# A change to a kernel

A Trainium2 kernel in raw Bass. Each change is traced through the code before it is run; then its result is given, and at the end why.

## The inputs

From the reference program:

~~~python
kernel_name = 'mk_conv_attn_hybrid_d4_conv_nhwc128_r2_65a61b'
~~~

The reference program's inputs, by name, type and shape:

~~~text
x: float32 [2, 32, 32, 64]
L0_conv_w_in: float32 [256, 64]
L0_conv_conv_w: float32 [128, 1, 3, 3]
L0_conv_conv_b: float32 [128]
L0_conv_x_proj_w: float32 [4, 40, 128]
L0_conv_dt_w: float32 [4, 128, 8]
L0_conv_dt_b: float32 [4, 128]
L0_conv_A_logs: float32 [512, 16]
L0_conv_Ds: float32 [512]
L0_conv_ln_w: float32 [128]
L0_conv_ln_b: float32 [128]
L0_conv_w_out: float32 [64, 128]
L1_conv_Wf: float32 [64, 64]
L1_conv_bf: float32 [64]
L1_conv_Wi: float32 [64, 64]
L1_conv_bi: float32 [64]
L1_conv_Wd: float32 [64, 64]
L1_conv_bd: float32 [64]
L1_conv_A_real: float32 [32, 7, 7]
L1_conv_A_imag: float32 [32, 7, 7]
L1_conv_B_real: float32 [32, 7, 7]
L1_conv_B_imag: float32 [32, 7, 7]
L2_attn_w_in: float32 [384, 64]
L2_attn_w_out: float32 [64, 128]
L2_attn_b_out: float32 [64]
L2_attn_ln_w: float32 [64]
L2_ffn_router_w: float32 [64, 8]
L2_ffn_router_b: float32 [8]
L2_ffn_expert_w: float32 [8, 64, 64]
L2_ffn_expert_b: float32 [8, 64]
L3_attn_v_matrix: float32 [4, 8, 1, 64, 64]
L3_attn_q_matrix: float32 [4, 8, 1, 64, 64]
L3_ffn_sigma: float32 [16]
L3_ffn_phi: float32 [2048, 16]
L3_ffn_M_u: float32 [4, 3, 64, 64]
L3_ffn_M_phi_plus: float32 [4, 16, 64, 64]
L3_ffn_M_phi_minus: float32 [4, 16, 64, 64]
L3_ffn_log_weights: float32 [4]
L3_ffn_gumbel: float32 [4]
~~~

## The kernel

This version passes the check below. Parts that the changes do not touch are left out, as marked.

~~~python
from contextlib import ExitStack
import numpy as np
import concourse.bass as bass
from concourse import mybir
F32 = mybir.dt.float32
F32R = mybir.dt.float32r
ALU = mybir.AluOpType
ACT = mybir.ActivationFunctionType
AX = mybir.AxisListType
ADD, SUB, MUL, MAX, MIN = ALU.add, ALU.subtract, ALU.mult, ALU.max, ALU.min
P = 128
B, H, W, C = 2, 32, 32, 64
L = H * W
HALF = L // 2
DI, NS, RANK = 128, 16, 8
DIRS = (1, 2, 3, 0)
ND = len(DIRS)
BLOCKS = ND * B
UNITS = BLOCKS * NS
# ... lines 20 to 26 left out
LAYERS, LH = 4, 8
KF = 16
# ... lines 29 to 34 left out
for _name, _n in (("ident", P), ("pair", P), ("pick", NS), ("low", 1), ("mean", P), ("center", P),
                  ("heads", P), ("split", P), ("merge", 4 * P), ("rank", E), ("sign", 1)):
# ... lines 37 to 40 left out
V_CONVB, V_D, V_LNW, V_LNB, V_BF, V_BI, V_BD, V_BOUT, NVEC = 0, 1, 5, 6, 7, 9, 11, 13, 14
# ... lines 42 to 51 left out
def wait(engine, sem, value):
    if isinstance(value, int) and value <= 0:
        return
    engine.wait_ge(sem, value)
def program(nc, x_cm, consts, vec, rows, w_in, conv_w, w_dt, w_bc, par, w_out, w_gate, ab, dft,
            w_qv, w_k, w_attn, w_router, w_expert, b_expert, v_t, q_t, phi, sigma, m_phi, m_u, out):
    with ExitStack() as ctx:
# ... lines 59 to 61 left out
        def sig(name):
            if name not in sems:
                sems[name] = ctx.enter_context(nc.semaphore(name))
            return sems[name]
# ... lines 66 to 76 left out
        ps = ctx.enter_context(nc.psum_tensor("ps", [P, 8, HALF], F32))
        def banks(a, n=2):
            return ps[:, a:a + n, :].rearrange("p a n -> p (a n)")
# ... lines 80 to 88 left out
        ident = con("ident")
        sel = sb("sel", [P, NS, P], F32R)
        PAD, FRONT, STACKED = 34 * 34, 22 * DI, 2 * HALF
        stack = sb("stack", [P, max(B * PAD + FRONT + STACKED, 8 * TOE)], F32R)
# ... lines 93 to 99 stand in the diff
        def take(n):
            a = cut[0]
            cut[0] += n
            assert cut[0] <= AREA, cut
            return area[:, a:a + n]
        xc = take(B * L).rearrange("p (b n) -> p b n", b=B)
        delta = take(2 * L).rearrange("p (s n) -> p s n", s=2)
        u_in = take(2 * L).rearrange("p (s n) -> p s n", s=2)
# ... lines 108 to 113 stand in the diff
        dft_sb = take(2 * L).rearrange("p (r n) -> p r n", r=2)
        ab_sb = take(P)[0:2 * KK].rearrange("p (f m) -> p f m", f=2)
        w_z = take(ND * P).rearrange("p (k m) -> p k m", k=ND)
        rows_high = take(HALF)
        w_rows = take(ND * 64).rearrange("p (k a m) -> p k a m", k=ND, a=2)
        spec = take(2 * L).rearrange("p (r n) -> p r n", r=4)
        ai2, bi2 = (take(L).rearrange("p (r n) -> p r n", r=2) for _ in range(2))
        size2, rstd = take(L), take(L)
        scaled_out = c_sb[:, 0, :]
        x_norm = prod[:, 0, :]
        mags, scales = y_first, squares
        rows_raw, rows_mask = tok[:, 0:4, :].rearrange("p j n -> p (j n)"), tok[:, 4:8, :].rearrange("p j n -> p (j n)")
        high = lambda t: t.bitcast(F32R)
        def c_raw(n):
            return rows_raw if n else y_first[:, 0:HALF]
        w_dt_sb = c_sb[0:RANK, 0, :].rearrange("p (a k m) -> p a k m", a=2, k=ND)
        w_front = state[:, 0:2, :].rearrange("p s n -> p (s n)")[:, 0:11 * DI]
        w_taps, w_in_sb = w_front[:, 0:9 * DI], w_front[:, 9 * DI:]
        convw_b = state[:, 2:4, :].rearrange("p s n -> p (s n)")[:, 0:9 * DI]
        cut[0] = 0
        xn1, sp_f, sp_i, sp_r, sp_a, sp_x, sp_d, sp_o, sp_v, sp_m, sp_n, sp_s = (take(L) for _ in range(12))
        cut[0] = 0
# ... lines 136 to 143 left out
        cut[0] = 0
        v_tok, q_e, q_t_sb, k_e, k_tok = (take(2 * L) for _ in range(5))
        cut[0] = tail
# ... lines 147 to 155 left out
        cut[0] = KF * TOE + 4 * L
# ... lines 157 to 163 left out
        cut[0] = later
# ... lines 165 to 168 left out
        cut[0] = tail
        fin = ln_c
        z_gate = sb("z_gate", [P, B, L])
        u_t = z_gate[:].rearrange("p b n -> p (b n)")[:, 0:2 * (HALF + 1)].rearrange("p (t n) -> p t n", t=2)
        w_gate_sb = sb("w_gate_sb", [P, 3, 2, 64])
        par_sb = sb("par_sb", [P, ND, 17])
        floors = sb("floors", [P, ND, NS])
# ... lines 176 to 183 left out
        front_hl = spare[:, B * PAD:B * PAD + FRONT].rearrange("p (s n) -> p s n", s=2)
        b_rows = spare[0:64, B * PAD + FRONT:B * PAD + FRONT + STACKED].rearrange("p (s n) -> p s n", s=2)
        xn_hl = sel[:].rearrange("p i m -> p (i m)").rearrange("p (s n) -> p s n", s=2)
        toep_hl = [t.rearrange("p (a s n) -> p a s n", a=2, s=2) for t in (
# ... lines 188 to 194 stand in the diff
                count[0] += 1
                ins.then_inc(sem, 1)
                if hold:
                    engine.wait_ge(sem, count[0])
            return link
        def block_of(u):
            n, i = divmod(u, NS)
            b, k = divmod(n, ND)
            return n, b, k, i
        def half(ap, h):
            return ap[:, h * HALF:(h + 1) * HALF]
        def c_landed(engine, u):
            engine.wait_ge(sig(f"c_in_{u % COPIES}"), 16 * (u // COPIES + 1))
        def scan_order(t, k):
            if k == 3:
                return t
            if k == 1:
                return t[:, ::-1]
            turned = t.rearrange("p (h w) -> p w h", h=H)
            return turned if k == 0 else turned[:, ::-1, ::-1]
        def part(view, k, h):
            return half(view, h) if k % 2 else view[:, 16 * h:16 * h + 16, :]
        def lines(t, k):
            return t if k % 2 else t.rearrange("p (w h) -> p w h", w=W)
# ... lines 219 to 239 stand in the diff
            return t[:, 0:HALF], t[:, HALF:L]
        tau, det = halves(sp_d)
        tau2, det2 = halves(sp_o)
        gap, lam2 = halves(sp_x)
# ... lines 244 to 251 left out
        def recurrence(dve, link):
# ... lines 253 to 255 left out
            def both(t):
                return t.unsqueeze(1).broadcast_to([P, 2, HALF])
# ... lines 258 to 319 left out
        def norm_dve(dve, link, n, src, dst):
            for u in range(UN):
                ins = dve.bn_stats(bn[:, u, :], units(src)[:, u, :])
# ... lines 323 to 330 left out
            dve.tensor_tensor(units(dst), units(ln_c), over(st_rstd, C), MUL).then_inc(sig("normed"), 1)
        def norm_act(act, link, n):
            act.wait_ge(sig("norm_var"), n)
            link(act.activation(st_rstd, st_var, ACT.Ln, bias=eps5[:], scale=1.0 / C))
            act.activation(st_rstd, st_rstd, ACT.Exp, scale=-0.5).then_inc(sig("norm_rstd"), 1)
        def filtered(engine, p, g):
            s, t = divmod(g, 2)
            wait(engine, sig("convolved"), 4 * p + g + 1)
            if g == 0:
                wait(engine, sig("mixed"), 2 * p)
            b = 0 if engine is nc.scalar else 1
            dst = filt[64 * s:64 * s + 64, :, b, t * HALF:(t + 1) * HALF].rearrange("p a (y n) -> p y a n", y=2)
            src = ps[64 * b:64 * b + 64, 2 + 2 * (g % 2):4 + 2 * (g % 2), :].rearrange("p y (a n) -> p y a n", a=2)
            if b == 0:
                engine.activation(dst, src, ACT.Copy).then_inc(sig("filtered_0"), 1)
            else:
                engine.tensor_copy(dst, src).then_inc(sig("filtered_1"), 1)
# ... lines 348 to 358 left out
        def copy_g(engine, l, copy, src):
# ... lines 360 to 363 left out
            for row in range(2):
                at = slice(64 * row, 64 * row + 64)
                copy(g_two[at, b, at], src[own, own], *extra)
            copy(g_sb[own, own], src[own, own], *extra).then_inc(sig(f"g_ready_{b}"), 1)
        def back(engine):
            engine.wait_ge(sig("mixed"), KF)
            h = 0 if engine is nc.scalar else 1
            dst = y_back[:, h * HALF:(h + 1) * HALF].rearrange("p (g n) -> p g n", n=P)[:, :, ::-1]
            src = ps[:, h, :].rearrange("p (g n) -> p g n", n=P)
            if h == 0:
                engine.activation(dst, src, ACT.Copy).then_inc(sig("back_0"), 1)
            else:
                engine.tensor_copy(dst, src).then_inc(sig("back_1"), 1)
        block = ctx.enter_context(nc.Block())
        @block.sync
        def _(sp):
            def load(name, dst, src):
                sp.dma_start(dst, src).then_inc(sig(name), 16)
# ... lines 382 to 384 left out
            load("conv_w_in", convw_b, conv_w.broadcast_to([P, 9 * DI]))
# ... lines 386 to 390 left out
            load("rows_in", rowb[:], rows.broadcast_to([P, NROW]))
# ... lines 392 to 396 left out
            load("out_gate_in", dft_sb[0:2 * KK, :, :], dft)
            sp.wait_ge(*after("phi_scaled"))
            sp.dma_start(phi_dram.ap(), phi_sb).then_inc(sig("phi_out"), 16)
# ... lines 400 to 419 stand in the diff
            load("linear_weights_in", v_sb, v_t)
            load("linear_weights_in", q_sb, q_t)
            sp.wait_ge(sig("dve_recurred"), 1)
# ... lines 423 to 428 left out
            sp.wait_ge(sig("m_added"), 4)
            load("ar_in", ar_in, m_u)
            sp.wait_ge(*after("attn_done"))
            sp.wait_ge(sig("phi_out"), 16)
            for odd, cols in ((0, HALF), (1, HALF + 1)):
                src = bass.AP(phi_dram, 640 * odd + 1 - odd, [[1, P], [2 * 640, KF], [1, cols]])
                sp.dma_start(toep[:, :, odd * HALF:odd * HALF + cols], src).then_inc(sig("toep_in"), 16)
            for h in range(2):
                sp.wait_ge(sig("out_ready"), h + 1)
                sp.dma_start(out[:, h * HALF:(h + 1) * HALF], fin[:, h * HALF:(h + 1) * HALF]).then_inc(sig("stored"), 16)
            sp.wait_ge(sig("stored"), 32)
        @block.gpsimd
        def _(pool):
# ... lines 442 to 448 left out
            pool.tensor_tensor(w_taps.rearrange("p (t d) -> p t d", t=9), w_in_sb[:, 0:DI].unsqueeze(1).broadcast_to([P, 9, DI]),
                               convw_b.rearrange("p (t d) -> p t d", t=9), MUL).then_inc(reach("taps_ready"), 1)
            pool.wait_ge(sig("pair_in"), 16)
            pool.tensor_copy(sel[:], con("pick").unsqueeze(2).broadcast_to([P, NS, P])).then_inc(reach("sel_ready"), 1)
# ... lines 453 to 457 left out
            def weigh(u):
                pool.wait_ge(sig("scanned"), u + 1)
                c_landed(pool, u)
                wait(pool, sig("summed"), u - PRODS + 1)
# ... lines 462 to 495 stand in the diff
            for u in range(UNITS - 1):
# ... lines 497 to 522 stand in the diff
                    signed(bi2, 3)
                elif (n, i) == (4, 14):
                    pool.wait_ge(sig("y_copied"), 1)
                    pool.tensor_tensor(y_first, y_first, z_gate[:, 0, :], MUL).then_inc(sig("first_gated"), 1)
            for n, u in enumerate(range(1, UN, 2)):
# ... lines 528 to 554 left out
        def _(act):
# ... lines 556 to 560 left out
            act.activation(small[:, 5:6], small[:, 4:5], ACT.Exp, scale=-0.5).then_inc(sig("gn_rstd"), 1)
            act.wait_ge(sig("gn_out"), 1)
            for b in range(B):
                own = slice(64 * b, 64 * b + 64)
                act.activation(pads[b][own, 1:33, 1:33], x_norm[own].rearrange("p (h w) -> p h w", h=H),
                               ACT.Copy).then_inc(sig("x_high"), 1)
            act.wait_ge(*after("taps_ready"))
            act.activation(front_hl[:, 0, :], w_front, ACT.Copy).then_inc(sig("front_high"), 1)
            act.wait_ge(sig("w_dt_done"), 1)
            act.activation(w_z, ps[:, 6, :].rearrange("p (k m) -> p k m", k=ND),
                           ACT.Copy).then_inc(sig("w_dt_ready"), 1)
            act.wait_ge(sig("par_min"), 1)
            act.activation(par_sb[:, :, 0:16], par_sb[:, :, 0:16], ACT.Exp).then_inc(sig("par_exp"), 1)
            act.wait_ge(*after("pick_logits"))
            act.activation(small[:, 40:44], small[:, 36:40], ACT.Exp, bias=small[:, 45:46]).then_inc(reach("pick_exp"), 1)
            def soft(n, step):
                b, k = divmod(n, ND)
                if step == "z":
                    wait(act, sig("delta_ready"), n)
                    act.wait_ge(sig("z_done"), n + 1)
                    bias = par_sb[:, k, 16:17]
                    act.activation(ta, banks(BANK["z", n]), ACT.Abs, bias=bias).then_inc(sig("abs_ready"), 1)
                    act.activation(tz, banks(BANK["z", n]), ACT.Relu, bias=bias).then_inc(sig("relu_ready"), 1)
                elif step == "exp":
                    act.wait_ge(sig("abs_ready"), n + 1)
                    act.activation(te, ta, ACT.Exp, scale=-1.0).then_inc(sig("exp_ready"), 1)
                elif step == "one_plus":
                    act.wait_ge(sig("exp_ready"), n + 1)
                    act.activation(tw, te, ACT.Identity, bias=1.0).then_inc(sig("w_ready"), 1)
                elif step == "log":
                    act.wait_ge(sig("w_ready"), n + 1)
                    act.activation(ta, tw, ACT.Ln).then_inc(sig("log_ready"), 1)
                elif step == "rest":
                    act.wait_ge(sig("log_ready"), n + 1)
                    act.activation(tw, tw, ACT.Identity, bias=1.0, scale=-1.0).then_inc(sig("rest_ready"), 1)
            def rows_round(n):
# ... lines 597 to 603 stand in the diff
                else:
                    act.activation(c_raw(0)[64:128], src[64:128], ACT.Copy)
                act.activation(high(rows_high[0:64]), src[0:64], ACT.Copy).then_inc(sig("rows_rounded"), 1)
            def rows_masked(n):
                act.wait_ge(sig("rows_rounded"), n + 1)
                act.activation(rows_mask[0:64], rows_high[0:64], ACT.Copy, scale=con("low")[0:64]).then_inc(sig("rows_masked"), 1)
            def make_decay(u):
# ... lines 611 to 618 stand in the diff
                act.activation(xc[:, b, :], banks((0, 6)[b]), ACT.Silu,
                               bias=vecs[:, V_CONVB:V_CONVB + 1]).then_inc(sig("xc_ready"), 1)
            act.wait_ge(sig("par_neg"), 1)
            act.preload_act_table_set("silu_and_others")
# ... lines 623 to 625 left out
            for step in ("z", "exp", "one_plus", "log", "rest"):
                soft(0, step)
            rows_round(0)
            for u in range(DECAYS):
                make_decay(u)
            def gate_out(b):
                act.wait_ge(sig("gate_done"), b + 1)
                act.activation(z_gate[:, b, :], banks(BANK["gate", b]), ACT.Silu).then_inc(sig("z_ready"), 1)
            def spec_step(step):
                mag, scale, scale_b = half(mags, 0), half(scales, 0), half(scales, 1)
                if step == 0:
                    act.wait_ge(sig("spec_done"), 1)
# ... lines 638 to 663 stand in the diff
                    ins = act.activation(scaled[:, i, :], ident, ACT.Copy, scale=small[:, 56 + i:57 + i])
                ins.then_inc(sig("scaled_set"), 1)
            def first_image(step):
                if step == 0:
                    act.wait_ge(sig("summed"), UNITS // 2)
                    act.activation(y_first, banks(6), ACT.Copy)
                    act.activation(squares, banks(6), ACT.Square).then_inc(sig("y_copied"), 1)
                elif step == 1:
                    act.wait_ge(sig("var_done"), 1)
                    act.wait_ge(sig("skip_added"), 1)
                    act.activation(rstd[0:64], banks(BANK["var", 0])[0:64], ACT.Ln, bias=eps5[0:64]).then_inc(sig("var_logged"), 1)
                    act.wait_ge(sig("var_logged"), 1)
                    act.activation(rstd[0:64], rstd[0:64], ACT.Exp, scale=-0.5).then_inc(sig("first_rstd"), 1)
            def serve(kind, i):
                if kind == "z":
                    soft(i, "z")
# ... lines 680 to 685 stand in the diff
                    act.wait_ge(sig("skip_done"), 1)
                    act.activation(rstd, banks(BANK["skip", 0]), ACT.Copy).then_inc(sig("skip_copied"), 1)
                else:
                    first_image(1)
# ... lines 690 to 694 left out
            act.wait_ge(sig("phi_out"), 16)
            for u in range(UNITS):
                n, i = divmod(u, NS)
                if u + DECAYS < UNITS:
# ... lines 699 to 708 stand in the diff
                    act.wait_ge(sig("out_gate_in"), 64)
                    act.activation(w_out_w[:], w_out_sb[:], ACT.Copy, scale=vecs[:, V_LNW:V_LNW + 1])
                    act.activation(w_out_b[:], w_out_sb[:], ACT.Copy,
                                   scale=vecs[:, V_LNB:V_LNB + 1]).then_inc(sig("out_scaled"), 1)
                elif (n, i) == (2, 8):
                    spec_step(2)
                elif (n, i) == (2, 13):
# ... lines 716 to 727 stand in the diff
            for h in range(2):
                act.wait_ge(sig("y_var"), h + 1)
                own = half(rstd, h)[64:128]
                link(act.activation(own, ps[64:128, VAR_AT + h, :], ACT.Ln, bias=eps5[64:128]))
                act.activation(own, own, ACT.Exp, scale=-0.5).then_inc(sig("y_rstd"), 1)
            act.wait_ge(sig("gn_var"), 2)
            link(act.activation(small[:, 4:5], small[:, 3:4], ACT.Ln, bias=eps5[:]))
            act.activation(small[:, 5:6], small[:, 4:5], ACT.Exp, scale=-0.5).then_inc(sig("gn_rstd"), 1)
# ... lines 736 to 738 left out
            for r in range(2):
                bias = vecs[:, V_BD + r:V_BD + r + 1]
                ins = act.activation(pairs(sp_a)[:, r, :], ps[:, 4 + r, :], ACT.Abs, bias=bias)
            ins.then_inc(sig("gates_out"), 1)
            act.wait_ge(sig("gates_out"), 1)
            link(act.activation(sp_a, sp_a, ACT.Exp, scale=-1.0))
            act.activation(sp_a, sp_a, ACT.Ln, bias=1.0).then_inc(sig("gates_out"), 1)
            act.preload_act_table_set("sigmoid_and_others")
            for g, (dst, col) in enumerate(((sp_f, None), (sp_i, V_BI))):
                act.wait_ge(sig("gates_done"), 3 + g)
                for r in range(2):
                    bias = small[:, 26 + r:27 + r] if col is None else vecs[:, col + r:col + r + 1]
                    ins = act.activation(pairs(dst)[:, r, :], ps[:, 2 * g + r, :], ACT.Sigmoid, bias=bias)
                ins.then_inc(sig("gates_out"), 1)
            act.preload_act_table_set("natural_log_exp_and_others")
            def span_out(i):
                act.wait_ge(sig("m_summed"), i + 1)
                act.activation(w_seg.rearrange("p k (g e) -> p k g e", g=4)[:, :, 3 - i, :],
                               banks(6).rearrange("p (k e) -> p k e", k=KF), ACT.Copy).then_inc(sig("m_added"), 1)
            act.wait_ge(sig("trace_set"), 1)
            act.activation(sp_o, sp_d, ACT.Square).then_inc(sig("trace_sq"), 1)
# ... lines 760 to 765 left out
            act.activation(det2, det, ACT.Square).then_inc(sig("fourth_sq"), 1)
# ... lines 767 to 769 left out
            act.activation(r8_sq, r8, ACT.Square).then_inc(sig("eighth_sq"), 1)
            span_out(2)
            span_out(3)
            def to_tokens(n, dst, first=2):
                for h in range(2):
                    act.wait_ge(sig("turned"), 2 * n - 1 + h)
                    act.activation(dst[:, h * HALF:(h + 1) * HALF], ps[:, first + h, :],
                                   ACT.Copy).then_inc(sig("turned_out"), 1)
# ... lines 778 to 783 left out
            def v_and_q(h):
                act.wait_ge(sig("qv_done"), h + 1)
                act.activation(v_tok[:, h * L:(h + 1) * L], banks(2), ACT.Copy).then_inc(sig("v_out"), 1)
                act.wait_ge(sig("q_shifted"), h + 1)
                act.activation(q_e[:, h * L:(h + 1) * L], q_e[:, h * L:(h + 1) * L], ACT.Exp).then_inc(sig("q_exp"), 1)
            v_and_q(0)
            act.wait_ge(*after("k_turned"))
            act.activation(k_tok, ps[:, 4:8, :].rearrange("p a n -> p (a n)"), ACT.Copy).then_inc(reach("k_tok_ready"), 1)
            v_and_q(1)
            for h in range(2):
                act.wait_ge(sig("q_turned"), h + 1)
                act.activation(q_t_sb[:, h * L:(h + 1) * L], banks(2 * h), ACT.Copy).then_inc(sig("q_t_ready"), 1)
            for h in range(2):
                act.wait_ge(sig("attended"), h + 1)
                act.activation(xn[:, h * HALF:(h + 1) * HALF], ps[:, 6 + h, :], ACT.Identity,
                               bias=vecs[:, V_BOUT:V_BOUT + 1]).then_inc(sig("attended_out"), 1)
# ... lines 800 to 803 left out
            act.activation(gates[:, 0:P], gates[:, 0:P], ACT.Exp).then_inc(reach("r_exp"), 1)
            act.wait_ge(*after("g_turned"))
            act.activation(gates[:, 5 * P:6 * P], ps[:, 3, 0:P], ACT.Copy).then_inc(reach("g_t_ready"), 1)
# ... lines 807 to 810 left out
            for l in range(LAYERS):
                act.wait_ge(sig("t_done"), l + 1)
                act.activation(t_sb, ps[:, 3, :], ACT.Copy).then_inc(sig("t_out"), 1)
                act.wait_ge(sig("wt_done"), l + 1)
                act.activation(wt_sb, ps[:, 6, 0:P], ACT.Copy).then_inc(sig("wt_out"), 1)
                if l == 0:
                    act.wait_ge(sig("ar_in"), 16)
                    for i in range(4):
                        act.activation(ar_in[:, i, :], ar_in[:, i, :], ACT.Copy,
                                       scale=small[:, 56 + i:57 + i]).then_inc(sig("ar_weighted"), 1)
# ... lines 821 to 823 left out
            act.activation(wt_sb, ps[:, 6, 0:P], ACT.Copy).then_inc(reach("w_out_ready"), 1)
            def toep_high(k, parity, a):
                if not isinstance(k, int) or k >= 4:
                    act.wait_ge(sig("convolved"), 2 * (k - a) - 4)
                act.activation(toep_hl[parity][:, a, 0:1, :], toep[:, bass.ds(k, 1), :],
                               ACT.Copy).then_inc(sig("toep_high"), 1)
# ... lines 830 to 834 left out
            act.activation(xn_hl[:, 0, :], xn, ACT.Copy).then_inc(sig("xn_high"), 1)
            act.wait_ge(sig("turned"), 10)
            for t in range(2):
                act.activation(u_t[:, t, 1:HALF + 1].rearrange("p (q n) -> p q n", q=4),
                               banks(0).rearrange("p (q t n) -> p t q n", q=4, t=2)[:, t, :, ::-1],
                               ACT.Copy).then_inc(sig("u_t_ready"), 1)
# ... lines 841 to 843 left out
        def _(dve):
# ... lines 845 to 871 left out
            dve.tensor_scalar(floors[:], rates, STEP_MIN, None, MUL).then_inc(sig("par_neg"), 1)
# ... lines 873 to 892 left out
            link(dve.tensor_tensor(small[:, 56:60], hard, probs, ADD))
            dve.tensor_scalar(small[:, 60:64], small[:, 56:60], con("sign"), None, MUL).then_inc(reach("picked"), 1)
            dve.tensor_scalar(skip_w[:], con("center"), small[:, 24:25], None, MUL).then_inc(sig("skip_w_ready"), 1)
            def drive_unit(u):
# ... lines 897 to 910 stand in the diff
            dve.wait_ge(sig("relu_added"), 1)
            dve.wait_ge(sig("log_ready"), 1)
            dve.wait_ge(sig("rest_ready"), 1)
            dve.tensor_tensor(tz, tz, tw, ADD).then_inc(sig("rest_added"), 1)
            dve.wait_ge(sig("rest_added"), 1)
            dve.tensor_tensor(lines(delta[:, 0, :], 0), scan_order(tz, 0), scan_order(ta, 0),
                              ADD).then_inc(sig("delta_ready"), 1)
            dve.wait_ge(sig("rows_rounded"), 1)
            dve.scalar_tensor_tensor(b_rows[:, 0, :], rows_high[0:64], con("low")[0:64], ps[0:64, BANK["rows", 0], :],
                                     MUL, ADD).then_inc(sig("rows_ready"), 1)
            dve.wait_ge(sig("delta_ready"), 1)
            dve.tensor_tensor(lines(u_in[:, 0, :], 0), lines(delta[:, 0, :], 0),
                              scan_order(xc[:, 0, :], 0), MUL).then_inc(sig("u_ready"), 1)
# ... lines 924 to 933 stand in the diff
            dve.wait_ge(sig("summed"), UNITS - PRODS)
            for h in range(2):
                dve.tensor_tensor(half(prod[:, (UNITS - 1) % PRODS, :], h), half(state[:, (UNITS - 1) % STATES, :], h),
                                  half(c_sb[:, (UNITS - 1) % COPIES, :], h), MUL).then_inc(sig("weighed_last"), 1)
            for h in range(2):
                dve.wait_ge(sig("y_squared"), h + 1)
                dve.tensor_tensor(half(tz, h), ps[:, 6 + h, :], half(z_gate[:, 1, :], h), MUL).then_inc(sig("y_gated"), 1)
            dve.wait_ge(sig("first_rstd"), 1)
            dve.wait_ge(sig("skip_added"), 1)
            for h in range(2):
                dve.wait_ge(sig("y_rstd"), h + 1)
                dve.wait_ge(sig("l0_half"), h + 1)
                link(dve.tensor_tensor(half(scaled_out, h), ps[:, OUT_AT + h, :], half(rstd, h), MUL))
                link(dve.tensor_tensor(half(x_res[:], h), half(x_res[:], h), half(scaled_out, h), ADD))
            group_norm(x_res, 2)
            dve.tensor_scalar(xn1, x_res[:], small[:, 20:21], small[:, 5:6], SUB, MUL).then_inc(sig("gn_out"), 1)
# ... lines 950 to 956 stand in the diff
            quarters = lambda t: t.rearrange("p (q n t) -> p q n t", q=4, t=2)
            dve.tensor_tensor(quarters(xn_t)[:, :, ::-1, :], quarters(x_res[:]), quarters(banks(0)),
                              ADD).then_inc(reach("x2_ready"), 1)
# ... lines 960 to 964 left out
            q_banks = banks(0).rearrange("p (u h d) -> p u h d", u=8, h=HEADS)
            def q_half(h):
                st = small[:, 136 + 32 * h:168 + 32 * h]
                rep = st.rearrange("p (u h) -> p u h", u=8).unsqueeze(3).broadcast_to([P, 8, HEADS, DH])
# ... lines 969 to 1019 left out
            for u in range(UN):
# ... lines 1021 to 1025 left out
                dve.tensor_tensor(prods[u % 4].rearrange("p (e c) -> p e c", e=E),
                                  ps[:, 4 + u % 4, :].rearrange("p (e c) -> p e c", e=E),
                                  g2[:, u, :].unsqueeze(2).broadcast_to([P, E, C]), MUL).then_inc(sig("weighted"), 1)
# ... lines 1029 to 1043 left out
            for l in range(LAYERS):
                dve.wait_ge(sig("s_done"), l + 1)
                wait(dve, sig("wt_done"), l)
                for b in range(B):
                    r = slice(64 * b, 64 * b + 64)
                    ins = dve.scalar_tensor_tensor(is_sb[r, r], ps[r, 4, r], 1.0 / (L * LH), con("ident")[r, r],
                                                   MUL, ADD)
                ins.then_inc(sig("is_ready"), 1)
# ... lines 1052 to 1055 left out
            def toep_low(k, parity, a):
                dve.wait_ge(sig("toep_high"), k + 1)
                rows = toep_hl[parity]
                dve.tensor_tensor(rows[:, a, 1:2, :], toep[:, bass.ds(k, 1), :],
                                  rows[:, a, 0:1, :].bitcast(F32), SUB).then_inc(sig("toep_low"), 1)
# ... lines 1061 to 1075 left out
        def _(pe):
# ... lines 1077 to 1095 left out
            def gate(b):
                if b == 0:
                    pe.wait_ge(sig("relu_ready"), 1)
# ... lines 1099 to 1111 left out
            def project_rows(n):
                b, k = divmod(n, ND)
                for what in range(2):
                    for h in range(2):
                        at = 32 * (2 * what + h)
                        mm = pe.matmul(ps[at:at + 32, BANK["rows", n], :], w_rows[:, k, what, :],
                                       part(scan_order(xc[:, b, :], k), k, h), start=True, stop=True)
                mm.then_inc(sig("rows_done"), 1)
            def slot_free(at):
                kind, i = slots[at - 3]
                pe.wait_ge(sig(FREED[kind]), i + 1)
            def spread_b(u):
                n, b, k, i = block_of(u)
                if i == 0:
                    pe.wait_ge(sig("rows_ready"), n + 1)
                for h in range(2):
                    at = 32 * h
# ... lines 1129 to 1134 stand in the diff
                    if b == 0:
                        pe.wait_ge(sig("z_ready"), 2)
                        pe.wait_ge(sig("skip_w_ready"), 1)
                    else:
                        pe.wait_ge(sig("y_copied"), 1)
                    for h in range(2):
                        pe.matmul(ps[:, 6 + h, :], skip_w[:], half(xc[:, b, :], h), start=True, stop=False,
                                  skip_group_check=True)
                if u < UNITS - 1:
                    pe.wait_ge(sig("weighed"), u + 1)
                for h in range(2):
                    if u == UNITS - 1:
                        pe.wait_ge(sig("weighed_last"), h + 1)
                    mm = pe.matmul(ps[:, 6 + h, :], con("center"), half(prod[:, u % PRODS, :], h),
                                   start=False, stop=(u % (UNITS // 2) == UNITS // 2 - 1), skip_group_check=True)
                    if u == UNITS - 1:
                        mm.then_inc(sig("y_done"), 1)
                if u < UNITS - 1:
# ... lines 1153 to 1198 left out
            gate(0)
            pe.wait_ge(sig("consts_in"), 16)
            scanned, done = -1, 0
            for at in range(3, len(slots)):
                kind, i = slots[at]
                if (kind, i) == ("b", 4):
                    gate(1)
# ... lines 1206 to 1216 stand in the diff
            pe.wait_ge(sig("scanned"), UNITS - 1)
            pe.wait_ge(sig("first_gated"), 1)
            for h in range(2):
                project_out(0, h, y_first)
            for u in range(done, UNITS):
                sum_state(u)
            for h in range(2):
                pe.wait_ge(sig("y_squared"), h + 1)
                pe.matmul(ps[64:128, VAR_AT + h, :], con("mean")[:, 0:64], half(squares, h),
                          start=True, stop=True).then_inc(sig("y_var"), 1)
                pe.wait_ge(sig("y_gated"), h + 1)
                project_out(1, h, tz)
            pair_mean(2)
            pe.wait_ge(sig("gn_out"), 2)
            for bank, lhs in ((6, split), (4, w_gate_sb[:, 2]), (0, w_gate_sb[:, 0]), (2, w_gate_sb[:, 1])):
                for r in range(2):
                    for h in range(2):
                        mm = pe.matmul(ps[64 * h:64 * h + 64, bank + r, :], lhs[:, r, :], half(xn1, h),
# ... lines 1235 to 1239 left out
            for i in range(4):
                wait(pe, sig("m_added"), i)
# ... lines 1242 to 1318 left out
            for u in range(UN):
                if u == 4:
                    pe.wait_ge(*after("gates_ready"))
                    pe.transpose(ps[:, 3, 0:P], gates[:, P:2 * P], ident).then_inc(reach("g_turned"), 1)
# ... lines 1323 to 1337 left out
            for l in range(LAYERS):
# ... lines 1339 to 1352 left out
                wait(pe, sig("wt_out"), l)
                pe.matmul(ps[:, 6, 0:P], is_sb, wt_sb if l else ident, start=True, stop=True).then_inc(sig("wt_done"), 1)
# ... lines 1355 to 1358 left out
            pe.transpose(ps[:, 6, 0:P], wt_sb, ident).then_inc(reach("w_turned"), 1)
# ... lines 1360 to 1367 left out
            def convolve(p, parity, g):
# ... lines 1369 to 1371 left out
                for b in range(B):
                    wait(pe, sig(f"filtered_{b}"), 4 * p + g - 1)
                first = 0 if s == 0 else HALF + t
                for q in range(4):
                    j = 2 * q + (t ^ s)
                    for i, (x_part, row_part) in enumerate(((0, 0), (0, 1), (1, 0))):
                        for y in range(q // 2, 2):
                            at = max(q, 2 * y)
# ... lines 1380 to 1420 left out
            for g in (3, 2, 1, 0):
                lo, hi = SPANS[g]
                bank, at = lo // 256, lo % 256
# ... lines 1424 to 1439 left out
def constants():
# ... lines 1441 to 1454 left out
    for r in range(2):
        part("split")[:, r * 64:(r + 1) * 64] = p[:, None] == (q // 32 * 64 + r * 32 + q % 32)[None, :]
        for h in range(2):
            at = part("merge")[64 * h:64 * h + 64, (2 * h + r) * P:(2 * h + r + 1) * P]
            at[:] = (q // 32 * 64 + r * 32 + q % 32)[:, None] == p[None, :]
    k, t = np.arange(KK), np.arange(L)
    at = (12 + k[:, None] // 7) * (t[None, :] // W) + (12 + k[:, None] % 7) * (t[None, :] % W)
# ... lines 1462 to 1464 left out
def layouts(i):
# ... lines 1466 to 1484 left out
    rows = np.concatenate([i["L2_attn_ln_w"], i["L2_ffn_router_b"],
# ... lines 1486 to 1537 left out
~~~

## The check

Each version is built for the chip and then run in the instruction-level simulator with its race detector on. The run must end, and the outputs must be finite and agree with the reference within bounds. A version can fail by a data race, a semaphore race, a deadlock, NaN or inf, wrong values, a read of memory that it has not written, or a refusal by the build. The simulator fills memory that was never written with NaN and refuses most reads of bytes that still belong to an earlier tile.

## Change 1, to the kernel above

~~~diff
--- before.py
+++ after.py
@@ -93,7 +93,7 @@
         merge = con("merge").rearrange("p (h r m) -> p h r m", h=2, r=2)
         split = con("split").rearrange("p (r m) -> p r m", r=2)
         AREA = 36 * L - 640
-        DECAYS, STATES, PRODS, COPIES = 4, 4, 3, 3
+        DECAYS, STATES, PRODS, COPIES = 3, 4, 3, 3
         LAG = 2
         area = sb("area", [P, AREA])
         cut = [0]
@@ -108,6 +108,7 @@
         decay = take(DECAYS * L).rearrange("p (s n) -> p s n", s=DECAYS)
         state = take(STATES * L).rearrange("p (s n) -> p s n", s=STATES)
         prod = take(PRODS * L).rearrange("p (s n) -> p s n", s=PRODS)
+        aid = take(L)
         c_sb = take(COPIES * L).rearrange("p (s n) -> p s n", s=COPIES)
         y_first, squares = take(L), take(L)
         tz, ta, te, tw = take(L), take(L), take(L), take(L)
@@ -188,7 +189,7 @@
             spare[:, 0:4 * TOE], spare[:, 4 * TOE:8 * TOE])]
         sig_sb = sb("sig_sb", [2 * KF, 4])
         phi_dram = nc.dram_tensor("phi_scaled", [2 * KF, 640], F32)
-        c_dram = nc.dram_tensor("c_rows", [BLOCKS, NS, L], F32)
+        c_dram = nc.dram_tensor("c_rows", [BLOCKS, 2, NS, L], F32)
         def chainer(engine, sem):
             count = [0]
             def link(ins, hold=True):
@@ -219,21 +220,26 @@
         EXTRA = {1: ("spec", 0), 2: ("spec", 1), 3: ("skip", 0), 5: ("var", 0)}
         JOB_BEFORE = {2: ("gate", 0)}
         for _n in range(BLOCKS - 1):
-            JOB_BEFORE[NS * _n + 5] = ("z", _n + 1)
-            JOB_BEFORE[NS * _n + 9] = ("rows", _n + 1)
+            _first = NS * _n + (5 if _n == 0 else 3)
+            JOB_BEFORE[_first] = ("z", _n + 1)
+            JOB_BEFORE[_first + 3] = ("rows", _n + 1)
+            JOB_BEFORE[_first + 6] = ("soft", _n + 1)
             if _n in EXTRA:
                 JOB_BEFORE[NS * _n + 13] = EXTRA[_n]
+        AIDED = [NS * _n + _i for _n in range(1, BLOCKS) for _i in ((1, 7, 12) if _n < BLOCKS - 1 else (1, 5, 9, 12))]
         slots = []
         for _u in range(UNITS):
             if _u in JOB_BEFORE:
                 slots.append(JOB_BEFORE[_u])
-            slots.append(("b", _u))
+            slots.append(("a" if _u in AIDED else "b", _u))
         BANK = {turn: 2 * (at % 3) for at, turn in enumerate(slots)}
         BANK["z", 0], BANK["rows", 0], BANK["gate", 1] = 4, 2, 6
-        FREED = {"z": "relu_ready", "b": "scanned", "rows": "rows_rounded", "gate": "z_ready", "spec": "spec_out",
+        FREED = {"z": "relu_ready", "b": "scanned", "a": "scanned", "soft": "delta_ready", "rows": "rows_rounded", "gate": "z_ready", "spec": "spec_out",
                  "skip": "skip_copied", "var": "var_logged"}
         SERVED = {u - 3: turn for u, turn in JOB_BEFORE.items() if u > 2}
         OUT_AT, VAR_AT = BANK["b", UNITS - 3], BANK["b", UNITS - 2]
+        def own_drives(u):
+            return u - sum(v < u for v in AIDED)
         def drive_pair(u):
             return banks(BANK["b", u])
         def halves(t):
@@ -400,20 +406,30 @@
             def c_rows_out(n):
                 sp.wait_ge(sig("rows_rounded"), n + 1)
                 src = c_raw(n)
-                for h in range(2):
-                    at = 64 + 32 * h
-                    sp.dma_start(c_dram.ap()[n, :, h * HALF:(h + 1) * HALF],
-                                 src[at:at + NS, :]).then_inc(sig("c_rows_out"), 16)
+                for what in ((0, 1) if n else (1,)):
+                    for h in range(2):
+                        at = 64 * what + 32 * h
+                        sp.dma_start(c_dram.ap()[n, what, :, h * HALF:(h + 1) * HALF],
+                                     src[at:at + NS, :]).then_inc(sig("c_rows_out"), 16)
+            def b_row_in(v):
+                at = AIDED.index(v)
+                if at:
+                    sp.wait_ge(sig("scanned"), AIDED[at - 1] + 1)
+                n, i = divmod(v, NS)
+                sp.wait_ge(sig("c_rows_out"), 32 + 64 * n)
+                sp.dma_start(aid, c_dram.ap()[n, 0, i:i + 1, :].broadcast_to([P, L])).then_inc(sig("b_in"), 16)
             c_rows_out(0)
             for u in range(UNITS):
                 n, i = divmod(u, NS)
                 if i == 0:
-                    sp.wait_ge(sig("c_rows_out"), 32 * (n + 1))
+                    sp.wait_ge(sig("c_rows_out"), 32 + 64 * n)
                 wait(sp, sig("weighed"), u - COPIES + 1)
                 sp.dma_start(c_sb[:, u % COPIES, :],
-                             c_dram.ap()[n, i:i + 1, :].broadcast_to([P, L])).then_inc(sig(f"c_in_{u % COPIES}"), 16)
+                             c_dram.ap()[n, 1, i:i + 1, :].broadcast_to([P, L])).then_inc(sig(f"c_in_{u % COPIES}"), 16)
                 if i == 10 and n < BLOCKS - 1:
                     c_rows_out(n + 1)
+                if u + 3 in AIDED:
+                    b_row_in(u + 3)
             sp.wait_ge(sig("l0_half"), 2)
             for i in range(4):
                 load("m_in", m_in[i], m_phi[:, i])
@@ -462,34 +478,24 @@
                 k = block_of(u)[2]
                 pool.tensor_tensor(scan_order(prod[:, u % PRODS, :], k), lines(state[:, u % STATES, :], k),
                                    lines(c_sb[:, u % COPIES, :], k), MUL).then_inc(sig("weighed"), 1)
-            def soft_sum(n, step):
-                if step == 0:
-                    pool.wait_ge(sig("exp_ready"), n + 1)
-                    pool.tensor_tensor(tz, tz, te, ADD).then_inc(sig("relu_added"), 1)
-                elif step == 1:
-                    pool.wait_ge(sig("relu_added"), n + 1)
-                    pool.wait_ge(sig("rest_ready"), n + 1)
-                    pool.tensor_tensor(tz, tz, tw, ADD).then_inc(sig("rest_added"), 1)
-                elif step == 2:
-                    pool.wait_ge(sig("rest_added"), n + 1)
-                    pool.wait_ge(sig("log_ready"), n + 1)
-                    wait(pool, sig("decayed"), NS * (n - 1))
-                    k = n % ND
-                    pool.tensor_tensor(lines(delta[:, n % 2, :], k), scan_order(tz, k), scan_order(ta, k),
-                                       ADD).then_inc(sig("delta_ready"), 1)
-                else:
-                    b, k = divmod(n, ND)
-                    pool.wait_ge(sig("delta_ready"), n + 1)
-                    wait(pool, sig("driven"), NS * (n - 1))
-                    pool.tensor_tensor(lines(u_in[:, n % 2, :], k), lines(delta[:, n % 2, :], k),
-                                       scan_order(xc[:, b, :], k), MUL).then_inc(sig("u_ready"), 1)
+            def soft_sum(n):
+                b, k = divmod(n, ND)
+                pool.wait_ge(sig("delta_ready"), n + 1)
+                wait(pool, sig("driven"), own_drives(NS * (n - 1)))
+                pool.tensor_tensor(lines(u_in[:, n % 2, :], k), lines(delta[:, n % 2, :], k),
+                                   scan_order(xc[:, b, :], k), MUL).then_inc(sig("u_ready"), 1)
+            def aid_drive(v):
+                n, at = v // NS, AIDED.index(v)
+                pool.wait_ge(sig("u_ready"), n + 1)
+                pool.wait_ge(sig("b_in"), 16 * (at + 1))
+                pool.tensor_tensor(aid, aid, u_in[:, n % 2, :], MUL).then_inc(sig("pool_driven"), 1)
             def split_rows(n):
                 pool.wait_ge(sig("rows_masked"), n)
-                wait(pool, sig("b_spread"), NS * (n - 1))
+                wait(pool, sig("b_spread"), own_drives(NS * (n - 1)))
                 pool.tensor_tensor(b_rows[:, n % 2, :], rows_raw[0:64], rows_mask[0:64], ADD).then_inc(sig("rows_ready"), 1)
-            def pair_sum(t, made, name):
-                pool.wait_ge(sig(made), 1)
-                pool.tensor_tensor(t[:, 0:HALF], t[:, 0:HALF], t[:, HALF:L], ADD).then_inc(sig(name), 1)
+            def pair_sum(t, made):
+                pool.wait_ge(sig("spec_act"), made)
+                pool.tensor_tensor(t[:, 0:HALF], t[:, 0:HALF], t[:, HALF:L], ADD).then_inc(sig("spec_pool"), 1)
             def signed(dst, r):
                 pool.tensor_scalar(dst[:, 0, :], spec[:, r, :], -1.0, None, MUL)
                 pool.tensor_copy(dst[:, 1, :], spec[:, r, :]).then_inc(sig("signed"), 1)
@@ -497,26 +503,28 @@
                 n, i = divmod(u, NS)
                 weigh(u)
                 if n < BLOCKS - 1:
-                    if i in (4, 6, 8, 10):
-                        soft_sum(n + 1, (i - 4) // 2)
-                    elif i == 9:
+                    if i == (12 if n == 0 else 10):
+                        soft_sum(n + 1)
+                    elif i == (8 if n == 0 else 6):
                         split_rows(n + 1)
+                if u + 3 in AIDED:
+                    aid_drive(u + 3)
                 if (n, i) == (1, 14):
-                    pair_sum(mags, "spec_sq", "mag_sq")
+                    pair_sum(mags, 1)
                 elif (n, i) == (3, 1):
-                    pair_sum(scales, "scale_logs", "scale_sum")
+                    pair_sum(scales, 2)
                 elif (n, i) == (3, 12):
-                    pool.wait_ge(sig("scale_exp"), 1)
+                    pool.wait_ge(sig("spec_act"), 3)
                     for r in range(2):
                         ins = pool.tensor_tensor(spec[:, r, :], half(scales, 0), spec[:, r, :], MUL)
-                    ins.then_inc(sig("spec_ready"), 1)
+                    ins.then_inc(sig("spec_pool"), 1)
                 elif (n, i) == (3, 14):
                     pool.wait_ge(sig("skip_copied"), 1)
                     pool.tensor_tensor(x_res[:], x_res[:], rstd, ADD).then_inc(sig("skip_added"), 1)
                 elif (n, i) == (4, 12):
-                    pair_sum(size2, "size_sq", "size_ready")
+                    pair_sum(size2, 4)
                 elif (n, i) == (5, 12):
-                    pool.wait_ge(sig("spec_ready"), 1)
+                    pool.wait_ge(sig("spec_pool"), 3)
                     signed(ai2, 1)
                 elif (n, i) == (5, 14):
                     pool.wait_ge(sig("spec_out"), 2)
@@ -597,7 +605,7 @@
                 act.wait_ge(sig("rows_done"), n + 1)
                 wait(act, sig("rows_ready"), n)
                 if n:
-                    wait(act, sig("c_rows_out"), 32 * n)
+                    wait(act, sig("c_rows_out"), 64 * n - 32)
                 src = ps[:, BANK["rows", n], :]
                 if n:
                     act.activation(rows_raw, src, ACT.Copy)
@@ -611,8 +619,14 @@
                 n, b, k, i = block_of(u)
                 if i == 0:
                     act.wait_ge(sig("delta_ready"), n + 1)
-                wait(act, sig("scanned"), u - DECAYS + 1)
-                act.activation(decay[:, u % DECAYS, :], delta[:, n % 2, :], ACT.Exp, bias=floors[:, k, i:i + 1],
+                if u in AIDED:
+                    kind, before = slots[slots.index(("a", u)) - 3]
+                    act.wait_ge(sig(FREED[kind]), before + 1)
+                    dst = banks(BANK["a", u])
+                else:
+                    wait(act, sig("scanned"), u - DECAYS + 1)
+                    dst = decay[:, u % DECAYS, :]
+                act.activation(dst, delta[:, n % 2, :], ACT.Exp, bias=floors[:, k, i:i + 1],
                                scale=par_sb[:, k, i:i + 1]).then_inc(sig("decayed"), 1)
             def conv_out(b):
                 act.wait_ge(sig("conv_done"), b + 1)
@@ -638,26 +652,26 @@
                     act.activation(spec[:, 0:2, :].rearrange("p r n -> p (r n)"), banks(BANK["spec", 0]), ACT.Copy).then_inc(sig("spec_out"), 1)
                     act.wait_ge(sig("spec_out"), 1)
                     act.activation(mags, spec[:, 0:2, :].rearrange("p r n -> p (r n)"),
-                                   ACT.Square).then_inc(sig("spec_sq"), 1)
+                                   ACT.Square).then_inc(sig("spec_act"), 1)
                 elif step == 1:
                     act.wait_ge(sig("spec_done"), 2)
                     act.activation(spec[:, 2:4, :].rearrange("p r n -> p (r n)"), banks(BANK["spec", 1]), ACT.Copy, scale=0.1).then_inc(sig("spec_out"), 1)
                 elif step == 2:
-                    act.wait_ge(sig("mag_sq"), 1)
+                    act.wait_ge(sig("spec_pool"), 1)
                     link(act.activation(scale, mag, ACT.Ln, bias=eps8[:]))
                     link(act.activation(mag, scale, ACT.Exp, scale=0.5))
                 elif step == 3:
                     act.activation(scale_b, mag, ACT.Ln, bias=eps8[:])
                     link(act.activation(scale, mag, ACT.Exp, scale=-1.0))
-                    act.activation(scale, scale, ACT.Ln, bias=1.0).then_inc(sig("scale_logs"), 1)
+                    act.activation(scale, scale, ACT.Ln, bias=1.0).then_inc(sig("spec_act"), 1)
                 elif step == 4:
-                    act.wait_ge(sig("scale_sum"), 1)
+                    act.wait_ge(sig("spec_pool"), 2)
                     link(act.activation(scale, scale, ACT.Exp, scale=-1.0))
-                    act.activation(scale, scale, ACT.Copy, scale=0.95).then_inc(sig("scale_exp"), 1)
+                    act.activation(scale, scale, ACT.Copy, scale=0.95).then_inc(sig("spec_act"), 1)
                 elif step == 5:
-                    act.wait_ge(sig("spec_ready"), 1)
+                    act.wait_ge(sig("spec_pool"), 3)
                     act.activation(size2.rearrange("p (r n) -> p r n", r=2), spec[:, 0:2, :],
-                                   ACT.Square).then_inc(sig("size_sq"), 1)
+                                   ACT.Square).then_inc(sig("spec_act"), 1)
             def weigh_ident():
                 act.wait_ge(*after("picked"))
                 for i in range(8):
@@ -680,6 +694,12 @@
                 elif kind == "rows":
                     rows_round(i)
                     rows_masked(i)
+                elif kind == "soft":
+                    k = i % ND
+                    act.wait_ge(sig("soft_done"), i)
+                    wait(act, sig("decayed"), NS * (i - 1))
+                    act.activation(lines(delta[:, i % 2, :], k), scan_order(banks(BANK["soft", i]), k),
+                                   ACT.Copy).then_inc(sig("delta_ready"), 1)
                 elif kind == "spec":
                     spec_step(i)
                 elif kind == "skip":
@@ -699,10 +719,10 @@
                     make_decay(u + DECAYS)
                 if u in SERVED:
                     serve(*SERVED[u])
-                if i == 3 and n < BLOCKS - 1:
+                if i == (3 if n == 0 else 1) and n < BLOCKS - 1:
                     soft(n + 1, "exp")
                     soft(n + 1, "one_plus")
-                elif i == 4 and n < BLOCKS - 1:
+                elif i == (4 if n == 0 else 2) and n < BLOCKS - 1:
                     soft(n + 1, "log")
                     soft(n + 1, "rest")
                 elif (n, i) == (0, 13):
@@ -716,12 +736,12 @@
                     spec_step(3)
                 elif (n, i) == (3, 8):
                     spec_step(4)
-                elif (n, i) == (4, 1):
-                    first_image(0)
                 elif (n, i) == (4, 8):
                     spec_step(5)
                 elif (n, i) == (BLOCKS - 1, 8):
                     weigh_ident()
+                if (n, i) == (4, 2):
+                    first_image(0)
             for h in range(2):
                 act.wait_ge(sig("y_done"), h + 1)
                 act.activation(half(squares, h), ps[:, 6 + h, :], ACT.Square).then_inc(sig("y_squared"), 1)
@@ -897,14 +917,19 @@
                 n, b, k, i = block_of(u)
                 if i == 0:
                     dve.wait_ge(sig("u_ready"), n + 1)
-                dve.wait_ge(sig("b_spread"), u + 1)
+                dve.wait_ge(sig("b_spread"), own_drives(u) + 1)
                 dve.tensor_tensor(drive_pair(u), drive_pair(u), u_in[:, n % 2, :], MUL).then_inc(sig("driven"), 1)
             def scan_unit(u):
                 dve.wait_ge(sig("decayed"), u + 1)
-                dve.wait_ge(sig("driven"), u + 1)
                 wait(dve, sig("weighed"), u - STATES + 1)
-                dve.tensor_tensor_scan(state[:, u % STATES, :], decay[:, u % DECAYS, :], drive_pair(u), 0.0,
-                                       MUL, ADD).then_inc(sig("scanned"), 1)
+                if u in AIDED:
+                    dve.wait_ge(sig("pool_driven"), AIDED.index(u) + 1)
+                    dve.tensor_tensor_scan(state[:, u % STATES, :], banks(BANK["a", u]), aid, 0.0,
+                                           MUL, ADD).then_inc(sig("scanned"), 1)
+                else:
+                    dve.wait_ge(sig("driven"), own_drives(u) + 1)
+                    dve.tensor_tensor_scan(state[:, u % STATES, :], decay[:, u % DECAYS, :], drive_pair(u), 0.0,
+                                           MUL, ADD).then_inc(sig("scanned"), 1)
             dve.wait_ge(sig("exp_ready"), 1)
             dve.wait_ge(sig("relu_ready"), 1)
             dve.tensor_tensor(tz, tz, te, ADD).then_inc(sig("relu_added"), 1)
@@ -924,10 +949,10 @@
             drive_unit(0)
             for u in range(UNITS):
                 early = u + 1 not in JOB_BEFORE
-                if early and u + 1 < UNITS:
+                if early and u + 1 < UNITS and u + 1 not in AIDED:
                     drive_unit(u + 1)
                 scan_unit(u)
-                if not early:
+                if not early and u + 1 not in AIDED:
                     drive_unit(u + 1)
             dve.wait_ge(sig("scanned"), UNITS)
             c_landed(dve, UNITS - 1)
@@ -950,7 +975,7 @@
             dve.wait_ge(sig("gates_done"), 1)
             dve.tensor_copy(sp_x, banks(6)).then_inc(sig("x_out"), 1)
             dve.wait_ge(sig("signed"), 2)
-            dve.wait_ge(sig("size_ready"), 1)
+            dve.wait_ge(sig("spec_pool"), 4)
             recurrence(dve, link)
             dve.sem_inc(sig("dve_recurred"), 1)
             dve.wait_ge(*after("l1_done"))
@@ -1129,6 +1154,13 @@
                     mm = pe.matmul(ps[:, BANK["b", u] + h, :], sel[at:at + 32, i, :], b_rows[at:at + 32, n % 2, :],
                                    start=True, stop=True)
                 mm.then_inc(sig("b_spread"), 1)
+            def soft_terms(n, h):
+                pe.wait_ge(sig("log_ready"), n + 1)
+                pe.wait_ge(sig("rest_ready"), n + 1)
+                for at, term in enumerate((tz, te, tw, ta)):
+                    mm = pe.matmul(ps[:, BANK["soft", n] + h, :], ident, half(term, h), start=(at == 0), stop=(at == 3))
+                if h == 1:
+                    mm.then_inc(sig("soft_done"), 1)
             def sum_state(u):
                 n, b, k, i = block_of(u)
                 if u % (UNITS // 2) == 0:
@@ -1206,11 +1238,15 @@
                 slot_free(at)
                 if kind == "b":
                     spread_b(i)
-                else:
+                elif kind == "soft":
+                    soft_terms(i, 0)
+                elif kind != "a":
                     job(kind, i)
-                if slots[at - 3][0] == "b":
+                if slots[at - 1][0] == "soft":
+                    soft_terms(slots[at - 1][1], 1)
+                if slots[at - 3][0] in ("a", "b"):
                     scanned = slots[at - 3][1]
-                if i >= 4 or kind != "b":
+                if (i >= 4 or kind != "b") and kind != "soft":
                     for u in range(done, min(done + 2, scanned - LAG + 1)):
                         sum_state(u)
                         done = u + 1
~~~

### Trace

1. The diff in order.
- `DECAYS` goes from 4 to 3; `aid = take(L)` follows `prod`, so `decay` ends L earlier, `state` and `prod` move down L, and `c_sb` stays.
- `c_dram` gains a B/C axis.
- `JOB_BEFORE` moves z and rows and adds "soft"; `AIDED` units get kind "a" in `slots`/`BANK`; `FREED` and `own_drives` follow.
- SP: `c_rows_out` does four DMAs per block after block 0; `b_row_in` fills `aid`.
- Pool: three of four `soft_sum` steps go, `aid_drive` comes, and the spectral semaphores merge into `spec_act`/`spec_pool`.
- ACT: aided decays go to PSUM, "soft" writes `delta`, and `first_image(0)` moves to (4,2).
- DVE: aided scans and skipped drives.
- PE: `soft_terms`, fp32 identity matmuls into the soft bank pair.

2. Space. Decay+state+prod was 4+4+3 = 11L; now 3+4+3+1 = 11L. `AREA` holds. Could a later overlay hit a moved buffer? `sp_*` covers 0 to 12L. `xn1` is written after the final norm, and the rest of that group belongs to the same late phase. `m_in` is loaded after `l0_half`; its place is left out, so nothing rests on it.

3. The schedule. Block 0 has z, rows and soft before units 5, 8 and 11. Block n from 1 to 6 has them before 16n+3, +6 and +9, with aided units 16n+1, +7 and +12. Block 7 has 113, 117, 121 and 124. No aided unit heads a block or is a `JOB_BEFORE` key, so the i==0 waits on `rows_ready` and `u_ready` survive. `OUT_AT` and `VAR_AT` look up "b" 125 and 126, which are not aided, so both keys exist.

4. PSUM ownership of an aided decay. ACT waits `FREED[kind]` for `slots[at-3]`. For 16n+1 that is 16n-2; for 16n+7 (order 5, rows, 6, 7) it is 16n+5; for 16n+12 it is 16n+9; for 124 it is 121, kind "a". All mean "scanned", the last use of that bank pair. The pair's next user, at+3, waits `FREED["a"]`, also "scanned". No two engines meet in a bank here. PSUM also demands writes of a 4-byte dtype from ScalarE, and at most one PSUM tensor input for VectorE, as the Trainium skill's PSUM page states; the aided scan reads PSUM decay and SBUF `aid`, so it is legal.

5. Can ACT block on its own future? `make_decay(16n+7)` runs in trip 16n+4 and needs scan 16n+5. That decay came in trip 16n+2; its spread needs z's `relu_ready` from trip 16n; its drive precedes scan 16n+4. The rows job between them is served in trip 16n+3 and needs scan 16n+3. Every need points backwards.

6. The soft job. ACT serves it in trip 16n+6 and waits `soft_done`, posted after PE's slot for 16n+9. That slot needs scan 16n+7 (order 7, 8, soft, 9): decay from trip 16n+4, Pool drive at Pool trip 16n+4, `aid` from SP trip 16n+4. DVE first drives 16n+8, whose slot needs `rows_rounded`, from trip 16n+3. ACT has by then made decays through 16n+9. In block 0, trip 8 needs slot 11, hence scan 9; decays reach 11. No cycle there.

7. Are `tz, te, tw, ta` complete when PE reads them? `soft_terms` waits `log_ready` and `rest_ready`. `te` is covered because `one_plus` waited `exp_ready` before the log. `tz` has no wait in `soft_terms`, but the slot three after z waited `relu_ready` in `slot_free`, before the soft slot. Overwriting is guarded by `wait(act, sig("delta_ready"), n)` in step "z", and that count follows `soft_done`. The order relu+e+rest+log is the old sum order. The h=0 group finishes before the next spread; h=1 uses the second bank.

8. `delta` and `u_in`. ACT waits `decayed` 16(i-1) before rewriting `delta[i%2]`; Pool's old read of that slot lies behind `u_ready`, drives and scans on which ACT waited. The first ACT increment of `delta_ready` follows DVE's, since `make_decay(0)` waited for 1. Pool rewrites `u_in` after `driven` reaches `own_drives(16(n-1))`; its own aided reads lie behind `pool_driven`, the aided scans and Pool's own wait on `scanned` in `weigh`.

9. `aid`, one slot. `b_row_in` waits scan of the previous aided unit. The tightest pair is 121/124: SP trip 121 waits `scanned` 122. Scan 121 needs Pool trip 118 and the load from SP trip 118, and `weighed` 118. Pool then blocks in trip 121 until 124's row lands, while scan 122 needs only `weighed` 119. It clears. Each `b_in` load is issued after the last was consumed, so 16*(at+1) cannot be met early; the DMA page's warning about two transfers sharing a semaphore does not bite.

10. `c_rows_out` totals: 32 after block 0, 96 after block 1, 32+64n after block n. The waits 32+64n (SP) and 64n-32 in `rows_round(n)` name every increment issued so far. For unit 17, SP trip 14 follows `c_rows_out(1)` at trip 10. `c_dram[0,0]` is never written and never read, as block 0 has no aided unit. Rows 0 and 32 of `rows_raw` hold the B halves, all 128 rows being copied for n≥1, in the scan order that `u_in` has.

11. Drive counts. PE posts `b_spread` and DVE posts `driven` only for "b" units; `own_drives(u)+1` matches: for u=18, 18-1+1 = 18, units 0 to 16 and 18. At u=16 DVE skips the drive of 17, at u=17 it drives 18. At u=127 `u + 1 < UNITS` stops it.

12. `first_image(0)` at trip 66 waits `summed` 64. PE sums 63 when `scanned` is 65, in slot 67 (order 65, 66, z, 67). Scan 65 has its decay from trip 62 and Pool drive at 62; z was served in trip 64. Is the sum backlog small enough? Slot 66 allows up to 61 and z up to 62, two per slot, so a caught-up PE reaches 63 in slot 67. Even if late, PE's slot 68 needs scan 66 and slot 69 z's `relu_ready`, which are available with decays made through 69. Sum 64 then waits `y_copied`, which ACT posts.

13. Merged semaphores. `spec_act` is posted by ACT in steps 0, 3, 4, 5 as 1 to 4; `spec_pool` by Pool at (1,14), (3,1), (3,12), (4,12) as 1 to 4. Waits 1, 2, 3, 4 match, each with one posting engine in order. Other users of the old names in left-out lines cannot be judged.

14. Weighing. No printed line gives a fault. The riskiest new access is ACT writing an aided decay into the rotating PSUM pair; `act.wait_ge(sig(FREED[kind]), before + 1)` closes it, and "scanned" closes its release. The remaining risk is a left-out overlay or wait. The forecast is a pass.

Verdict before the run: it passes the check (chance of passing: 80 in 100).

### Result

The version passed the check. It also gave the right result on a Trainium2 chip.

## Why change 1 passed

A near version deadlocked:

~~~text
DeadlockException: Deadlock detected!
simulate(): machine quiescent with 42 timeline(s) still parked — deadlock:
  core 0 I-1520: parked on SemWait { wait: SyncWait { sync_type: semaphore, id: 178, ant_name: Some("rows_done"), wait_mode: sem_ge_imm, wait_value: Some(6), wait_reg: None }, receive_overhead_ns: 4 }
  core 0 I-2458: parked on SemWait { wait: SyncWait { sync_type: semaphore, id: 136, ant_name: Some("b_spread"), wait_mode: sem_ge_imm, wait_value: Some(60), wait_reg: None }, receive_overhead_ns: 7 }
[cut]
~~~

From that version to this one:

~~~diff
--- before.py
+++ after.py
@@ -737,10 +737,10 @@
                 elif (n, i) == (3, 8):
                     spec_step(4)
-                elif (n, i) == (4, 3):
-                    first_image(0)
                 elif (n, i) == (4, 8):
                     spec_step(5)
                 elif (n, i) == (BLOCKS - 1, 8):
                     weigh_ident()
+                if (n, i) == (4, 2):
+                    first_image(0)
             for h in range(2):
                 act.wait_ge(sig("y_done"), h + 1)
~~~

The tightest place is where ACT posts `y_copied`. PE reaches `sum_state(64)` in the slot of unit 68: `slots[at - 3]` is unit 66 and the bound `scanned - LAG + 1` is 65. There it halts on `pe.wait_ge(sig("y_copied"), 1)`, before spreading unit 69 and before the rows job for block 5.

The line that keeps this right is `if (n, i) == (4, 2):` with `first_image(0)`, in trip 66. Its own wait, `summed` 64, is met from PE's slot 67, and no job is served in that trip. The separate `if` matters: as an `elif` it would be shadowed by the branch `i == (4 if n == 0 else 2)`.

The near version called it at (4, 3), trip 67. There `serve(*SERVED[u])` comes first and runs rows job 5, since the job before unit 70 is served three trips earlier. ACT waits `rows_done` 6, as I-1520 shows; PE likely waits `y_copied`, which ACT would post next. I-2458 waits `b_spread` 60, which is `own_drives(69) + 1` = 69 - 10 + 1. PE's own wait is in the cut part of the message. The rule, that in-order queues must not wait on each other's later instructions, rests on the code and this message.

The trace in hindsight. The forecast was right. Step 12 decided it: sum 63 in slot 67, `first_image(0)` in trip 66, then sum 64 waiting `y_copied`; each number recounts. Step 12 did not try trip 67, where the rows job is served ahead of the call, nor the shadowing of (4, 2) inside the `elif` chain, and step 14 named the aided PSUM decay as riskiest instead of this call. Steps 2 and 13 left two matters open because lines are left out: where `m_in` lies, and other users of the old semaphore names. The result settles both for this version.

To carry over. When jobs move in a hand-scheduled multi-engine loop, recount for each one-off call which served job precedes it in its trip, and whether that job's producer is already waiting on the semaphore the call posts.
